# A change to a kernel

A Trainium2 kernel in Tile. Each change is traced through the code before it is run; then its result is given, and at the end why.

## The inputs

From the reference program:

~~~python
kernel_name = 'mk_flamingo_gated_d2_seqx_r4_80f387'
~~~

The reference program's inputs, by name, type and shape:

~~~text
x: float32 [8, 112, 512]
ctx_2048: float32 [8, 375, 512]
g_xattn: float32 [2]
g_ffn: float32 [2]
L0_xattn_decay: float32 []
L0_xattn_W_in: float32 [512, 512]
L0_xattn_b_in: float32 [512]
L0_xattn_W_out: float32 [512, 512]
L0_xattn_b_out: float32 [512]
L0_xattn_gamma: float32 [512]
L0_xattn_beta: float32 [512]
L0_ffn_router_w: float32 [32, 512]
L0_ffn_gate_w: float32 [32, 192, 512]
L0_ffn_up_w: float32 [32, 192, 512]
L0_ffn_down_w: float32 [32, 512, 192]
L1_xattn_W_fc: float32 [512, 512]
L1_xattn_b_fc: float32 [512]
L1_xattn_W_q: float32 [512, 512]
L1_xattn_b_q: float32 [512]
L1_xattn_W_k: float32 [512, 512]
L1_xattn_b_k: float32 [512]
L1_xattn_W_v: float32 [512, 512, 1, 1]
L1_xattn_b_v: float32 [512]
L1_ffn_w_router: float32 [2, 512]
L1_ffn_w_fc: float32 [2, 2048, 512]
L1_ffn_w_proj: float32 [2, 512, 2048]
~~~

## The kernel

This version passes the check below. Parts that the changes do not touch are left out, as marked.

~~~python
from contextlib import ExitStack
import concourse.bass as bass
import concourse.tile as tile
from concourse import mybir
from concourse.masks import make_identity
from concourse._compat import with_exitstack
F32 = mybir.dt.float32
F32R = mybir.dt.float32r
BF16 = mybir.dt.bfloat16
I32 = mybir.dt.int32
U32 = mybir.dt.uint32
AF = mybir.ActivationFunctionType
ALU = mybir.AluOpType
AX = mybir.AxisListType
P = 128
B = 8
T = 112
NTOK = B * T
D = 512
C = 4
S = 375
SP = 376
KC = 125
E0 = 32
I0 = 192
TOPK = 4
NX = 8
NH = 16
DH = 32
HID = 2048
NHC = HID // P
CAP1 = 512
PACE = 1.4
LEAD = 16
EPS = 1e-5
WROW = 2560
AUX = D + 2
TABW = 256
NXALL = 27
OOB = 1 << 20
@with_exitstack
def kernel_body(
    ctx: ExitStack,
    tc: tile.TileContext,
    x: bass.AP,
    ctxT: bass.AP,
    scal: bass.AP,
    rows: bass.AP,
# ... lines 49 to 52 left out
    w_moe: bass.AP,
    w_fc: bass.AP,
    w_q: bass.AP,
    w_k: bass.AP,
    w_v: bass.AP,
    rt2: bass.AP,
    f_fc: bass.AP,
    f_pr: bass.AP,
    out: bass.AP,
):
    nc = tc.nc
    PSUM = bass.MemoryType.PSUM
    G = nc.gpsimd
    pinned = [False]
    class Engine:
        def __init__(self, e):
            self.e = e
        def __getattr__(self, name):
            f = getattr(self.e, name)
            def call(*a, **k):
                r = f(*a, **k)
                return tc.keep_in_program_order(r) if pinned[0] else r
            return call
    V, A, PE = Engine(nc.vector), Engine(nc.scalar), Engine(nc.tensor)
    const = ctx.enter_context(tc.tile_pool(name="const", bufs=1))
    arena_p = ctx.enter_context(tc.tile_pool(name="arena", bufs=1))
    sm = ctx.enter_context(tc.tile_pool(name="sm", bufs=3))
    ps_p = ctx.enter_context(tc.tile_pool(name="ps", bufs=1, space=PSUM))
    dram = ctx.enter_context(tc.tile_pool(name="dram", bufs=1, space=bass.MemoryType.DRAM))
    F_W, R_W = 17560, 32864
    arena_f = arena_p.tile([P, F_W], F32, name="arena_f")
    arena_r = arena_p.tile([P, R_W], F32R, name="arena_r")
    def reg(off, shape, dt=F32, parts=P):
        n = 1
        for d in shape:
            n *= d
        assert off + n <= (R_W if dt == F32R else F_W), (off, shape)
        v = (arena_r if dt == F32R else arena_f)[:parts, off : off + n]
        if dt == I32:
            v = v.bitcast(dt)
        if len(shape) == 2:
            v = v.rearrange("p (a b) -> p a b", b=shape[1])
        elif len(shape) == 3:
            v = v.rearrange("p (a b c) -> p a b c", b=shape[1], c=shape[2])
        return v
    class Ring:
        def __init__(self, off, n=1, words=0):
            self.at = list(off) if isinstance(off, (list, tuple)) else [off + i * words for i in range(n)]
            self.i = 0
        def next(self, shape, dt=F32, parts=P):
            o = self.at[self.i % len(self.at)]
            self.i += 1
            return reg(o, shape, dt, parts)
    banks = ps_p.tile([P, 8, 512], F32, name="banks")
    class Banks:
        def __init__(self, *at):
            self.at = at
            self.i = 0
        def next(self):
            k = self.at[self.i % len(self.at)]
            self.i += 1
            return banks[:, k, :] if isinstance(k, int) else banks[:, k[0] : k[1] + 1, :]
    def lo_of(lo, src, hi, eng=None):
        (eng or V).tensor_tensor(lo, src, hi.bitcast(F32), ALU.subtract)
    def mm3(o, ah, al, bh, bl, start, stop):
        PE.matmul(o, ah, bh, start=start, stop=False)
        PE.matmul(o, ah, bl, start=False, stop=False)
        PE.matmul(o, al, bh, start=False, stop=stop)
    def rsqrt(o, var, n, name):
        v = sm.tile([T, n], F32, tag="rs_v", name=f"rsv_{name}")
        V.tensor_scalar(v, var, EPS, None, ALU.add)
        yi = sm.tile([T, n], I32, tag="rs_i", name=f"rsi_{name}")
# ... lines 125 to 127 left out
        t = sm.tile([T, n], F32, tag="rs_t", name=f"rst_{name}")
        for it in range(3):
            V.tensor_tensor(t, y, y, ALU.mult)
            V.tensor_tensor(t, t, v, ALU.mult)
            dst = o if it == 2 else y
            V.scalar_tensor_tensor(dst, t, 1.5, y, ALU.add, ALU.mult)
    ident = const.tile([P, P], F32, name="ident")
    make_identity(nc, ident)
    ones_bf = const.tile([T, T], BF16, name="ones_bf")
    G.memset(ones_bf, 1.0)
    tri = const.tile([T, T], BF16, name="tri")
    G.memset(tri, 1.0)
    G.affine_select(tri, tri, pattern=[[1, T]], compare_op=ALU.is_gt, fill=0.0, base=0, channel_multiplier=-1)
    iota_e = const.tile([T, E0], F32, name="iota_e")
    G.iota(iota_e, pattern=[[1, E0]], base=0, channel_multiplier=0, allow_small_or_imprecise_dtypes=True)
    tok_id = const.tile([T, B], I32, name="tok_id")
    G.iota(tok_id, pattern=[[T, B]], base=0, channel_multiplier=1)
    tw = const.tile([T, B, TOPK, 2], F32, name="tw")
    G.tensor_copy(tw[:, :, 0, 0], tok_id)
    for k in range(1, TOPK):
        G.tensor_scalar(tw[:, :, k, 0], tw[:, :, 0, 0], -float(OOB), None, ALU.add)
    scal_t = const.tile([P, 5], F32, name="scal_t")
    nc.sync.dma_start(scal_t, scal.broadcast_to([P, 5]))
    cols_t = const.tile([P, 4, C], F32, name="cols_t")
    nc.sync.dma_start(cols_t, cols)
    wx = [reg(i * 2048, [C, D], F32R) for i in range(6)]
    stage = Ring(11160)
    def load_split(src, h, l, eng):
        r = stage.next([C, D])
        nc.sync.dma_start(r, src)
        for i in range(2):
            h_, l_, r_ = h[:, 2 * i : 2 * i + 2, :], l[:, 2 * i : 2 * i + 2, :], r[:, 2 * i : 2 * i + 2, :]
            A.copy(h_, r_)
            lo_of(l_, r_, h_, eng[i])
    k_d = dram.tile([B, C, 2, P, SP], F32R, name="k_d")
    v_d = dram.tile([B, KC, 3, D], F32, name="v_d")
    cf_r, sf_r, vo_r = Ring(8768), Ring(10272), Ring(10648)
    ch_r, cl_r = Ring(12288), Ring(13792)
    sh_r, sl_r = Ring([15296, 19808]), Ring([16800, 21312])
    kk_r = Ring(18304, 2, 752)
    MM, EV = "products", "the rest"
    ctx_banks = Banks(0, 1, 2, 3)
    class Stream:
        def __init__(self, ring):
            self.ring = ring
            self.late = None
        def product(self, piece, then):
            ps = self.ring.next()
            for c in range(C):
                yield MM
                piece(ps, c)
                if c == 1:
                    yield from self.flush()
            self.late = lambda: then(ps)
        def flush(self):
            if self.late:
                yield EV
                self.late()
                self.late = None
    def ctx_batch(b):
        st = Stream(ctx_banks)
        cf = cf_r.next([C, SP])
        nc.sync.dma_start(cf, ctxT[b])
        if b == 0:
            load_split(w_fc, wx[0], wx[1], (V, V))
        yield EV
        ch, cl = ch_r.next([C, SP], F32R), cl_r.next([C, SP], F32R)
        A.copy(ch, cf)
        lo_of(cl, cf, ch, V if b == 0 else G)
        sh, sl = sh_r.next([C, SP], F32R), sl_r.next([C, SP], F32R)
        def sup(o):
            def piece(ps, c):
                mm3(ps[:, :SP], wx[0][:, c, o * P : (o + 1) * P], wx[1][:, c, o * P : (o + 1) * P],
                    ch[:, c, :], cl[:, c, :], c == 0, c == C - 1)
            def then(ps):
                sf = sf_r.next([SP])
                A.activation(sf, ps[:, :SP], AF.Relu, bias=cols_t[:, 0, o : o + 1])
                V.tensor_copy(sh[:, o, :], sf)
                lo_of(sl[:, o, :], sf, sh[:, o, :], G)
            return st.product(piece, then)
        def key(o):
            def piece(ps, c):
                mm3(ps[:, :SP], wx[2][:, c, o * P : (o + 1) * P], wx[3][:, c, o * P : (o + 1) * P],
                    sh[:, c, :], sl[:, c, :], c == 0, c == C - 1)
            def then(ps):
                kk = kk_r.next([2, SP], F32R)
                bk = cols_t[:, 2, o : o + 1]
                A.activation(kk[:, 0, :], ps[:, :SP], AF.Identity, bias=bk)
                V.scalar_tensor_tensor(kk[:, 1, :], ps[:, :SP], bk, kk[:, 0, :].bitcast(F32), ALU.add, ALU.subtract)
                nc.sync.dma_start(k_d[b, o].rearrange("s p t -> p s t").bitcast(F32), kk.bitcast(F32))
            return st.product(piece, then)
        def value(j):
            def piece(ps, c):
                mm3(ps[:KC, :], sh[:, c, j * KC : (j + 1) * KC], sl[:, c, j * KC : (j + 1) * KC],
                    wx[4][:, c, :], wx[5][:, c, :], c == 0, c == C - 1)
            def then(ps):
                vo = vo_r.next([D], parts=KC)
                A.copy(vo, ps[:KC, :])
                nc.sync.dma_start(v_d[b, :, j, :], vo)
            return st.product(piece, then)
        for o in range(C):
            yield from sup(o)
        if b == 0:
            load_split(w_k, wx[2], wx[3], (G, V))
            load_split(w_v, wx[4], wx[5], (G, G))
        for o in range(C):
            yield from key(o)
        for j in range(3):
            yield from value(j)
        yield from st.flush()
    def run(*gens):
        for g_ in gens:
            for _ in g_:
                pass
    NPRE, NFIRST = 6, 3
    run(ctx_batch(0))
    tg = const.tile([P, 5], F32, name="tg")
    A.activation(tg[:, 0:4], scal_t[:, 0:4], AF.Tanh)
    A.activation(tg[:, 4:5], scal_t[:, 4:5], AF.Sigmoid)
    one = const.tile([P, 1], F32, name="one")
    V.memset(one, 1.0)
    scan = reg(17048, [S])
    V.tensor_tensor_scan(scan, tg[:, 4:5].broadcast_to([P, S]), one.broadcast_to([P, S]), 0.0, ALU.mult, ALU.add)
    V.tensor_scalar(scan, scan, 1.0 / S, None, ALU.mult)
    csum = const.tile([P, 1], F32, name="csum")
    V.tensor_reduce(csum, scan, AX.X, ALU.add)
    mT = const.tile([P, C, B], F32, name="mT")
    cm_r = Ring(0, 2, 1504)
    chain = Banks(4, 5, 6, 7)
    junk = banks[:, 7, :S]
    for b in range(B):
        cm = cm_r.next([C, SP])
        nc.sync.dma_start(cm, ctxT[b])
        for c in range(C):
            V.tensor_tensor_reduce(junk, cm[:, c, :S], scan, 1.0, 0.0, ALU.mult, ALU.add, mT[:, c, b : b + 1])
    w_in_t = reg(3008, [C, D])
    nc.sync.dma_start(w_in_t, w_in)
    w_out_t = reg(5056, [C, D])
    nc.sync.dma_start(w_out_t, w_out)
    x_t = []
    for b in range(B):
        t = reg(13464 + b * D, [D], parts=T)
        if b < B - 1:
            nc.sync.dma_start(t, x[b * T : (b + 1) * T])
        x_t.append(t)
    summ = reg(8256, [D], parts=B)
    nc.sync.dma_start(summ, rows[:, 3].broadcast_to([B, D]))
    gb_t = reg(7104, [2, D], parts=T)
    nc.sync.dma_start(gb_t, rows[:, 0:2].broadcast_to([T, 2, D]))
    wrt_t = reg(8128, [C, E0])
    nc.sync.dma_start(wrt_t, w_rt)
    bv_t = const.tile([T, D], F32, name="bv_t")
    nc.sync.dma_start(bv_t, rows[:, 2].broadcast_to([T, D]))
    ztab = reg(13208, [2, 64, 2])
    G.memset(ztab, 0.0)
    G.memset(ztab[:, 0, :, 0], float(OOB))
    tab_d = [dram.tile([P, TABW, 2], F32, name=f"tab_d{k}") for k in range(TOPK)]
    for k in range(TOPK):
        nc.sync.dma_start(
            tab_d[k].rearrange("p (r n) t -> p r (n t)", n=64),
            ztab[:, min(k, 1)].rearrange("p n t -> p (n t)").unsqueeze(1).broadcast_to([P, TABW // 64, 128]),
        )
    nc.sync.dma_start(x_t[B - 1], x[(B - 1) * T :])
    bsum = const.tile([P, C], F32, name="bsum")
    V.tensor_scalar(bsum, cols_t[:, 3, :], csum, None, ALU.mult)
    uT = const.tile([P, C, B], F32, name="uT")
    pu = chain.next()
    for o in range(C):
        for c in range(C):
            PE.matmul(pu[:, o * B : (o + 1) * B], w_in_t[:, c, o * P : (o + 1) * P], mT[:, c, :], start=c == 0, stop=c == C - 1)
    V.tensor_tensor(
        uT, pu[:, 0 : C * B].rearrange("p (o b) -> p o b", b=B), bsum.unsqueeze(2).broadcast_to([P, C, B]), ALU.add
    )
    pz = chain.next()
    for c in range(C):
        PE.matmul(pz[:B, :], uT[:, c, :], w_out_t[:, c, :], start=c == 0, stop=c == C - 1)
    V.tensor_tensor(summ, summ, pz[:B, :], ALU.add)
    G.tensor_scalar(gb_t, gb_t, tg[:T, 0:1], None, ALU.mult)
    G.tensor_scalar(bv_t, bv_t, tg[:T, 1:2], None, ALU.mult)
    xn_d = dram.tile([NTOK, D], F32, name="xn_d")
    x2_d = dram.tile([NTOK, D], F32, name="x2_d")
    y_r = Ring(0, 4, 512)
    xn_r = Ring(2048, 4, 512)
    xnT_r = Ring(4096, 2, 448)
    oh_r = Ring(4992, 2, 256)
    cum0 = const.tile([T, B + 1, E0], BF16, name="cum0")
    V.memset(cum0[:, 0, :], 0.0)
    def stats(src, mv, name):
        st = sm.tile([T, 6], F32, tag="st", name=f"st{name}")
        V.bn_stats(st, src)
        V.bn_aggr(mv, st)
    def scales(mv, n, name):
        rs = sm.tile([T, n], F32, tag="rs", name=f"rs{name}")
        rsqrt(rs, mv[:, :, 1], n, name)
        nm = sm.tile([T, n], F32, tag="nm", name=f"nm{name}")
        V.scalar_tensor_tensor(nm, mv[:, :, 0], -1.0, rs, ALU.mult, ALU.mult)
        return rs, nm
    def route(b0, n, pl):
        bs = slice(b0, b0 + n)
        o_ = 5504 + b0 // 2 % 2 * 80
        mx8, ix8 = reg(o_, [n, 8], parts=T), reg(o_ + 16, [n, 8], I32, parts=T).bitcast(U32)
        idf, wts, pos = [reg(o_ + 32 + 8 * i, [n, TOPK], parts=T) for i in range(3)]
        blk, adr = [reg(o_ + 56 + 8 * i, [n, TOPK], I32, parts=T) for i in range(2)]
        for i in range(n):
            V.max(mx8[:, i, :], pl[:, i, :])
            V.max_index(ix8[:, i, :], mx8[:, i, :], pl[:, i, :])
        V.tensor_copy(idf, ix8[:, :, 0:TOPK])
        oh = oh_r.next([n * TOPK, E0], parts=T)
        V.tensor_tensor(
            oh,
# ... lines 338 to 341 left out
        mask = sm.tile([T, n, E0], BF16, tag="mask", name=f"mask_{b0}")
# ... lines 343 to 348 left out
        PE.matmul(pp, ones_bf, cum0[:, bs, :].rearrange("p t e -> p (t e)"), start=False, stop=True)
        V.tensor_tensor(wts, mx8[:, :, 0:TOPK], mx8[:, :, 0:1].broadcast_to([T, n, TOPK]), ALU.subtract)
        A.activation(wts, wts, AF.Exp)
        oh4 = oh.rearrange("p (t k) e -> p t k e", k=TOPK)
# ... lines 353 to 360 left out
        ws = sm.tile([T, n], F32, tag="ws", name=f"ws_{b0}")
# ... lines 362 to 373 left out
    for g in range(2):
        mv = const.tile([T, 4, 2], F32, name=f"mva_{g}")
        for i in range(4):
            stats(x_t[4 * g + i], mv[:, i, :], f"a_{g}_{i}")
        rs = const.tile([T, 4], F32, name=f"rsa_{g}")
        rsqrt(rs, mv[:, :, 1], 4, f"a{g}")
        nm = const.tile([T, 4], F32, name=f"nma_{g}")
        V.scalar_tensor_tensor(nm, mv[:, :, 0], -1.0, rs, ALU.mult, ALU.mult)
        x_sc.append((rs, nm))
    for g in range(2):
        rs, nm = x_sc[g]
        mv2 = sm.tile([T, 4, 2], F32, tag="mv", name=f"mvb_{g}")
        pys = []
        for i in range(4):
            b = 4 * g + i
            y = y_r.next([D], parts=T)
            A.activation(y, x_t[b], AF.Identity, bias=nm[:, i : i + 1], scale=rs[:, i : i + 1])
            py = chain.next()[:T, :]
            PE.matmul(py, ident[:B, b : b + 1].broadcast_to([B, T]), summ, start=True, stop=False)
            PE.matmul(py, ident[:T, :T], y, start=False, stop=True)
            stats(py, mv2[:, i, :], f"b_{b}")
            G.tensor_tensor(x_t[b], x_t[b], gb_t[:, 1, :], ALU.add)
            pys.append(py)
        rs2, nm2 = scales(mv2, 4, f"b{g}")
        mv3 = sm.tile([T, 4, 2], F32, tag="mv", name=f"mvc_{g}")
        xns = []
        for i in range(4):
            b = 4 * g + i
            xn = xn_r.next([D], parts=T)
            A.activation(xn, pys[i], AF.Identity, bias=nm2[:, i : i + 1], scale=rs2[:, i : i + 1])
            (G if i % 2 == 0 else V).tensor_tensor(xn, xn, gb_t[:, 0, :], ALU.mult)
            V.tensor_tensor(x_t[b], x_t[b], xn, ALU.add)
            stats(x_t[b], mv3[:, i, :], f"c_{b}")
            xns.append(xn)
        rs3, nm3 = scales(mv3, 4, f"c{g}")
        for r in range(2):
            pl = None
            for i in range(2 * r, 2 * r + 2):
                b = 4 * g + i
                xn = xns[i]
                A.activation(xn, x_t[b], AF.Identity, bias=nm3[:, i : i + 1], scale=rs3[:, i : i + 1])
                nc.sync.dma_start(xn_d[b * T : (b + 1) * T], xn)
                nc.sync.dma_start(x2_d[b * T : (b + 1) * T], x_t[b])
                pt = chain.next()
                for c in range(C):
                    PE.transpose(pt[:, c * T : (c + 1) * T], xn[:, c * P : (c + 1) * P], ident[:T, :T])
                xnT = xnT_r.next([C * T])
                A.copy(xnT, pt[:, : C * T])
                if pl is None:
                    pl = chain.next()[:T, 0 : 2 * E0].rearrange("p (t e) -> p t e", e=E0)
                for c in range(C):
                    PE.matmul(pl[:, i % 2, :], xnT[:, c * T : (c + 1) * T], wrt_t[:, c, :], start=c == 0, stop=c == C - 1)
            route(4 * g + 2 * r, 2, pl)
    tabr = reg(13464, [TOPK, 2 * E0])
    for k in range(TOPK):
        nc.sync.dma_start(tabr[:, k, :], tab_d[k][:, 0:E0].rearrange("p n t -> p (n t)"))
    tab = const.tile([P, TABW, 2], F32, name="tab")
    sidx = const.tile([P, E0], I32, name="sidx")
    gidx = const.tile([P, E0], I32, name="gidx")
    def indices(t, si, gi):
        V.tensor_copy(si, t[:, :, 0])
        V.tensor_scalar(gi, t[:, :, 0], float(NTOK - 1), None, ALU.min)
    V.tensor_reduce(tab[:, 0:E0, :].rearrange("p n t -> p (n t)"), tabr.rearrange("p k n -> p n k"), AX.X, ALU.add)
    indices(tab[:, 0:E0, :], sidx, gidx)
    for b in range(1, NFIRST):
        run(ctx_batch(b))
    pcnt = chain.next()[:1, 0:E0]
    PE.matmul(pcnt, ones_bf[:, 0:1], cum0[:, B, :], start=True, stop=True)
    xbi = const.tile([1, E0], I32, name="xbi")
    V.tensor_scalar(xbi, pcnt, 1.0, -1.0, ALU.max, ALU.add)
    V.tensor_scalar(xbi, xbi, 7, None, ALU.arith_shift_right)
    xb = const.tile([1, E0], F32, name="xb")
    V.tensor_copy(xb, xbi)
    inc = const.tile([1, E0], F32, name="inc")
    V.tensor_tensor_scan(inc, one[0:1].broadcast_to([1, E0]), xb, 0.0, ALU.mult, ALU.add)
    le = reg(4096, [NXALL, E0], parts=1)
    V.tensor_tensor(
        le,
        inc.unsqueeze(1).broadcast_to([1, NXALL, E0]),
        iota_e[0:1, 0:NXALL].unsqueeze(2).broadcast_to([1, NXALL, E0]),
        ALU.is_le,
    )
    ex_f = const.tile([1, NXALL + 1], F32, name="ex_f")
    V.tensor_reduce(ex_f[:, 0:NXALL], le, AX.X, ALU.add)
    V.tensor_scalar(ex_f[:, NXALL : NXALL + 1], inc[:, E0 - 1 : E0], float(NX), -float(NX), ALU.max, ALU.add)
    cx_f = const.tile([1, NXALL], F32, name="cx_f")
    V.tensor_tensor(le, le, xb.unsqueeze(1).broadcast_to([1, NXALL, E0]), ALU.mult)
    V.tensor_reduce(cx_f, le, AX.X, ALU.add)
    V.tensor_tensor(cx_f, iota_e[0:1, 0:NXALL], cx_f, ALU.subtract)
    none = const.tile([1, NXALL], F32, name="none")
    V.tensor_scalar(none, ex_f[:, 0:NXALL], float(E0), 7.0, ALU.is_ge, ALU.mult)
# ... lines 465 to 468 left out
    eid = const.tile([1, NXALL + 1], I32, name="eid")
    V.tensor_copy(eid, ex_f)
    cid = const.tile([1, NXALL], I32, name="cid")
    V.tensor_copy(cid, cx_f)
    tabx = reg(13720, [TOPK, 2 * (TABW - E0)])
    for k in range(TOPK):
        nc.sync.dma_start(tabx[:, k, :], tab_d[k][:, E0:TABW].rearrange("p n t -> p (n t)"))
    V.tensor_reduce(tab[:, E0:TABW, :].rearrange("p n t -> p (n t)"), tabx.rearrange("p k n -> p n k"), AX.X, ALU.add)
    tx = const.tile([P, NX, 2], F32, name="tx")
    for i in range(NX):
        col = nc.vector.value_load(cid[0:1, i : i + 1], min_val=E0, max_val=TABW - 1)
        V.tensor_copy(tx[:, i : i + 1, :], tab[:, bass.ds(col, 1), :])
    sidx_x = const.tile([P, NX], I32, name="sidx_x")
    gidx_x = const.tile([P, NX], I32, name="gidx_x")
    indices(tx, sidx_x, gidx_x)
    raw_r = Ring([11160, 0, 1280, 2560, 3840, 12440, 13720, 15000, 16280])
    xg_r, sg_r, h_r, yo_r = Ring(5824, 2, 512), Ring(6848, 2, 192), Ring(7232, 2, 256), Ring(7744, 2, 512)
    ws_r = Ring(19808, 2, 5120)
    xh_r, xl_r = Ring(30048, 2, 512), Ring(31072, 2, 512)
    hh_r, hl_r = Ring(32096, 2, 256), Ring(32608, 2, 128)
    turn_banks, prod_banks = Banks(4, 5), Banks((0, 1), (2, 3))
    ctx_banks.at = (6, 7)
    sh_r.at, sl_r.at = [15296], [16800]
    def moe_block(blk, iv=None):
        ra, rb = raw_r.next([1280]), raw_r.next([1280])
        if iv is not None:
            rv = nc.sync.value_load(eid[0:1, bass.ds(iv + NX, 1)], min_val=0, max_val=E0 - 1)
            src = w_moe[bass.ds(rv, 1)].rearrange("o p w -> (o p) w")
            col = nc.vector.value_load(cid[0:1, bass.ds(iv + NX, 1)], min_val=E0, max_val=TABW - 1)
            tcol = const.tile([P, 1, 2], F32, name="tcol")
            V.tensor_copy(tcol, tab[:, bass.ds(col, 1), :])
            scol = const.tile([P, 1], I32, name="scol")
            gcol = const.tile([P, 1], I32, name="gcol")
            indices(tcol, scol, gcol)
            wcol = tcol[:, 0, 1:2]
        elif blk < E0:
            src = w_moe[blk]
            gcol, scol, wcol = gidx[:, blk : blk + 1], sidx[:, blk : blk + 1], tab[:, blk, 1:2]
        else:
            i = blk - E0
            rv = nc.sync.value_load(eid[0:1, i : i + 1], min_val=0, max_val=E0 - 1)
            src = w_moe[bass.ds(rv, 1)].rearrange("o p w -> (o p) w")
            gcol, scol, wcol = gidx_x[:, i : i + 1], sidx_x[:, i : i + 1], tx[:, i, 1:2]
        nc.sync.dma_start(ra, src[:, 0:1280])
        nc.sync.dma_start(rb, src[:, 1280:2560])
        ws = ws_r.next([5120], F32R)
        wh, wl = ws[:, 0:2560], ws[:, 2560:5120]
        A.copy(wh[:, 0:1280], ra)
        lo_of(wl[:, 0:1280], ra, wh[:, 0:1280])
        A.copy(wh[:, 1280:2560], rb)
        lo_of(wl[:, 1280:2048], rb[:, 0:768], wh[:, 1280:2048])
        lo_of(wl[:64, 2048:2560], rb[:64, 768:1280], wh[:64, 2048:2560], G)
        xg = xg_r.next([D])
        G.indirect_dma_start(
# ... lines 523 to 528 left out
        A.copy(xh, pt)
        lo_of(xl, pt, xh)
        pg = prod_banks.next()
        for c in range(C):
# ... lines 533 to 543 left out
        A.copy(hh, ph[:, : 2 * P])
        lo_of(hl, ph[:, 0:P], hh[:, 0:P])
        V.tensor_tensor(hh[64:128, P : 2 * P], ph[64:128, P : 2 * P], hh[64:128, P : 2 * P].bitcast(F32), ALU.subtract)
        py = pg[:, 1, :]
        mm3(py, hh[:, 0:P], hl, wh[:, 1536:2048], wl[:, 1536:2048], True, False)
# ... lines 549 to 551 left out
        A.activation(yo, py, AF.Copy, scale=wcol)
# ... lines 553 to 556 left out
    for blk in range(E0 + NX):
        moe_block(blk)
    for b in range(NFIRST, NPRE):
        run(ctx_batch(b))
    n_more = nc.values_load(eid[0:1, NXALL : NXALL + 1], min_val=0, max_val=NXALL - NX)
    with tc.For_i(0, n_more) as iv:
        moe_block("x", iv)
    NT4 = 4 * T
    n2_r = Ring(12580)
    xTh, xTl = reg(12288, [C, NT4], F32R), reg(14080, [C, NT4], F32R)
    rh, rl = reg(15872, [C, NT4], F32R), reg(17664, [C, NT4], F32R)
    for b in range(B):
        nc.sync.dma_start(x_t[b], x2_d[b * T : (b + 1) * T])
    def layernorm(xn, xt, name):
        st = sm.tile([T, 6], F32, tag="st", name=f"st{name}")
        V.bn_stats(st, xt)
        mv = sm.tile([T, 2], F32, tag="mv1", name=f"mv{name}")
        V.bn_aggr(mv, st)
        rs = sm.tile([T, 1], F32, tag="rs1", name=f"rs{name}")
        rsqrt(rs, mv[:, 1:2], 1, name)
        V.tensor_scalar(xn, xt, mv[:, 0:1], rs, ALU.subtract, ALU.mult)
    q_d = dram.tile([B, 2, P, C * T], F32R, name="q_d")
    wq = [reg(27904, [C, D], F32R), reg(29952, [C, D], F32R)]
    refT = reg(10788, [C, NT4])
    ref_banks = Banks(4, 5, 6, 7)
    SC = DH ** -0.5
    bq_t = const.tile([P, C], F32, name="bq_t")
    def ref_q(g):
        st = Stream(ref_banks)
        if g == 0:
            stage = reg(3072, [C, D])
            nc.sync.dma_start(stage, w_q)
            A.activation(stage, stage, AF.Copy, scale=-SC)
            V.tensor_scalar(bq_t, cols_t[:, 1, :], -SC, None, ALU.mult)
            A.copy(wq[0], stage)
            lo_of(wq[1], stage, wq[0])
        for i in range(4):
            yield EV
            b = 4 * g + i
            xn = n2_r.next([D], parts=T)
            layernorm(xn, x_t[b], f"n2_{b}")
            yield MM
            pt = ref_banks.next()
            for c in range(C):
                PE.transpose(pt[:, c * T : (c + 1) * T], xn[:, c * P : (c + 1) * P], ident[:T, :T])
            yield EV
            ptv = pt[:, : C * T].rearrange("p (c t) -> p c t", t=T)
            hi = xTh[:, :, i * T : (i + 1) * T]
            A.copy(hi, ptv)
            lo_of(xTl[:, :, i * T : (i + 1) * T], ptv, hi)
            G.tensor_tensor(x_t[b], x_t[b], bv_t, ALU.add)
        qq = reg(12288, [8, C * T], F32R)
        def ref(o):
            def piece(ps, c):
                mm3(ps[:, :NT4], wx[0][:, c, o * P : (o + 1) * P], wx[1][:, c, o * P : (o + 1) * P],
                    xTh[:, c, :], xTl[:, c, :], c == 0, c == C - 1)
            def then(ps):
                A.activation(refT[:, o, :], ps[:, :NT4], AF.Relu, bias=cols_t[:, 0, o : o + 1])
                V.tensor_copy(rh[:, o, :], refT[:, o, :])
                lo_of(rl[:, o, :], refT[:, o, :], rh[:, o, :])
            return st.product(piece, then)
        def query(o):
            def piece(ps, c):
                mm3(ps[:, :NT4], wq[0][:, c, o * P : (o + 1) * P], wq[1][:, c, o * P : (o + 1) * P],
                    rh[:, c, :], rl[:, c, :], c == 0, c == C - 1)
            def then(ps):
                bq = bq_t[:, o : o + 1]
                psv = ps[:, :NT4].rearrange("p (i t) -> p i t", t=T)
                qh, ql = qq[:, 0:4, o * T : (o + 1) * T], qq[:, 4:8, o * T : (o + 1) * T]
                A.activation(qh, psv, AF.Identity, bias=bq)
                V.scalar_tensor_tensor(ql, psv, bq, qh.bitcast(F32), ALU.add, ALU.subtract)
            return st.product(piece, then)
        for o in range(C):
            yield from ref(o)
        for o in range(C):
            yield from query(o)
        yield from st.flush()
        for i in range(4):
            nc.sync.dma_start(q_d[4 * g + i].rearrange("s p t -> p s t").bitcast(F32), qq[:, i : i + 5 : 4, :].bitcast(F32))
        for i in range(4):
            b = 4 * g + i
            yield MM
            prf = ref_banks.next()
            for c in range(C):
                PE.transpose(prf[:T, c * P : (c + 1) * P], refT[:, c, i * T : (i + 1) * T], ident)
            yield EV
            V.scalar_tensor_tensor(x_t[b], prf[:T, :], tg[:T, 1:2], x_t[b], ALU.mult, ALU.add)
    vb_r = Ring(0, 2, 1536)
    ks_r, qs_r = Ring(19808, 3, 1504), Ring(24320, 2, 1792)
    pe_r, pT_r = Ring(3072, 4, 376), Ring(4576, 6, 336)
    aT_r, t1_r = Ring(6592, 1, 448), Ring(7040)
    n3_r, ax_r = Ring(7552, 2, 512), Ring(8576, 2, AUX)
    rt2_t = reg(9604, [2, D], parts=T)
    NHB = B * NH
    s_banks, a_banks = Banks(0, 1, 2), Banks(3, 4, 5)
    cur = {}
    def load_b(b):
        qs = qs_r.next([4 * C * T], F32R, parts=96)
        G.dma_start(qs[0:32], q_d[b, 0].rearrange("(r j) t -> r (j t)", j=4))
        G.dma_start(qs[32:96], q_d[b].rearrange("s (r j) t -> (s r) (j t)", j=4))
        vb = vb_r.next([3, D], parts=KC)
        nc.sync.dma_start(vb, v_d[b])
        cur["b", b] = (qs.rearrange("p (j c t) -> p j c t", c=C, t=T), vb, sm.tile([T, C, 4], F32, tag="ssum", name=f"ssum_{b}"))
    def load_k(g):
        ks = ks_r.next([4 * SP], F32R, parts=96)
        kb = k_d[g // C, g % C]
        G.dma_start(ks[0:64], kb.rearrange("s (r j) t -> (s r) (j t)", j=4))
        G.dma_start(ks[64:96], kb[0].rearrange("(r j) t -> r (j t)", j=4))
        cur["k", g] = ks.rearrange("p (j t) -> p j t", t=SP)
    def score(h):
        b, c, j = h // NH, h // 4 % C, h % 4
        ps = s_banks.next()
        PE.matmul(ps[:T, :SP], cur["b", b][0][:, j, c, :], cur["k", h // 4][:, j, :], start=True, stop=True)
        cur["s", h] = ps
    def row_max(h):
        nmx = sm.tile([T, 1], F32, tag="nmx", name=f"nmx_{h}")
        V.tensor_reduce(nmx, cur["s", h][:T, :S], AX.X, ALU.min)
        cur["m", h] = nmx
    def prob(h):
        b, c, j = h // NH, h // 4 % C, h % 4
        pe = pe_r.next([S], parts=T)
        A.activation(pe, cur["s", h][:T, :S], AF.Exp, bias=cur["m", h], scale=-1.0, accum_out=cur["b", b][2][:, c, j : j + 1])
        cur["e", h] = pe
    def turn(h):
        pt = a_banks.next()
        for n in range(3):
            PE.transpose(pt[:KC, n * T : (n + 1) * T], cur["e", h][:, n * KC : (n + 1) * KC], ident[:T, :T])
        cur["u", h] = pt
    def fetch(h):
        pT = pT_r.next([3 * T], parts=KC)
        (V.tensor_copy if h % 8 in (1, 4, 6) else A.copy)(pT, cur["u", h][:KC, : 3 * T])
        cur["t", h] = pT
    def values(g):
# ... lines 690 to 702 left out
    def keep(g):
        b, c = g // C, g % C
        if c == 0:
            cur["a", b] = aT_r.next([C * T])
        A.copy(cur["a", b][:, c * T : (c + 1) * T], cur["o", g][:, 0:T])
    cum = const.tile([T, B + 1, 2], BF16, name="cum")
    V.memset(cum[:, 0, :], 0.0)
    def close(b):
# ... lines 711 to 714 left out
        V.reciprocal(ssum, ssum)
        yield
        t1 = t1_r.next([NH, DH], parts=T)
        V.tensor_tensor(
            t1,
# ... lines 720 to 724 left out
        V.scalar_tensor_tensor(x_t[b], t1, tg[:T, 1:2], x_t[b], ALU.mult, ALU.add)
        yield
        xn = n3_r.next([D], parts=T)
        layernorm(xn, x_t[b], f"n3_{b}")
        ax = ax_r.next([AUX], parts=T)
        G.tensor_copy(ax[:, :D], x_t[b])
        G.tensor_copy(ax[:, D + 1 : D + 2].bitcast(I32), tok_id[:, b : b + 1])
        yield from [None] * 4
        l2 = sm.tile([T, 2], F32, tag="l2", name=f"l2_{b}")
        for e in range(2):
            V.tensor_tensor_reduce(t1, xn, rt2_t[:, e, :], 1.0, 0.0, ALU.mult, ALU.add, l2[:, e : e + 1])
        mx = sm.tile([T, 1], F32, tag="mx2", name=f"mx2_{b}")
        V.tensor_tensor(mx, l2[:, 0:1], l2[:, 1:2], ALU.max)
        ex = sm.tile([T, 2], F32, tag="ex2", name=f"ex2_{b}")
        V.tensor_scalar(ex, l2, mx, None, ALU.subtract)
        m2 = sm.tile([T, 2], BF16, tag="m2", name=f"m2_{b}")
        V.tensor_tensor(m2[:, 1:2], l2[:, 1:2], l2[:, 0:1], ALU.is_gt)
        V.tensor_tensor(m2[:, 0:1], l2[:, 1:2], l2[:, 0:1], ALU.is_le)
        V.tensor_tensor(cum[:, b + 1, :], cum[:, b, :], m2, ALU.add)
        yield from [None] * 3
        es = sm.tile([T, 1], F32, tag="es2", name=f"es2_{b}")
        A.activation(ex, ex, AF.Exp, accum_out=es)
        pc = a_banks.next()
        PE.matmul(pc[:T, 0:2], tri, m2, start=True, stop=False)
        PE.matmul(pc[:T, 0:2], ones_bf, cum[:, b, :], start=False, stop=True)
        yield
        V.reciprocal(es, es)
        V.tensor_scalar(ax[:, D : D + 1], es, tg[:T, 3:4], None, ALU.mult)
        s2 = sm.tile([T, 2], F32, tag="s2", name=f"s2_{b}")
        V.tensor_tensor(s2, pc[:T, 0:2], m2, ALU.mult)
        s3 = sm.tile([T, 1], F32, tag="s3", name=f"s3_{b}")
        V.tensor_tensor(s3, s2[:, 0:1], s2[:, 1:2], ALU.add)
        s4 = sm.tile([T, 1], F32, tag="s4", name=f"s4_{b}")
        V.scalar_tensor_tensor(s4, s3, float(CAP1), m2[:, 1:2], ALU.is_ge, ALU.max)
        su = sm.tile([T, 1], I32, tag="su", name=f"su_{b}")
        V.scalar_tensor_tensor(su, s4, float(CAP1), s3, ALU.mult, ALU.add)
        G.indirect_dma_start(x3_d[:, :], bass.IndirectOffsetOnAxis(ap=su.bitcast(U32), axis=0), xn, None)
        G.indirect_dma_start(ax_d[:, :], bass.IndirectOffsetOnAxis(ap=su.bitcast(U32), axis=0), ax, None)
    class Filler:
        def __init__(self, *gens):
            self.gens = list(gens)
            self.kind = None
            self.done = 0
            self.step()
        def step(self):
            while self.gens:
                self.kind = next(self.gens[0], None)
                if self.kind is not None:
                    return
                self.gens.pop(0)
                self.done += 1
            self.kind = None
        def go(self, kind):
            if self.kind == kind:
                self.step()
        def until(self, n):
            while self.done < n and self.kind is not None:
                self.step()
    NS1 = 2 * CAP1
    NS1X = NS1 + NTOK - CAP1
    x3_d = dram.tile([NS1X, D], F32, name="x3_d")
    ax_d = dram.tile([NS1X, AUX], F32, name="ax_d")
    zaux = reg(1536, [AUX])
    G.memset(zaux, 0.0)
    G.memset(zaux[:, D + 1 : D + 2].bitcast(I32), OOB)
    run(ref_q(0))
    nc.sync.dma_start(
        x3_d.rearrange("(p r) d -> p r d", p=P),
# ... lines 793 to 798 left out
    nc.sync.dma_start(rt2_t, rt2.broadcast_to([T, 2, D]))
    ctx_banks.at = ref_banks.at = (6, 7)
    cf_r, sf_r, vo_r = Ring(10788), Ring(12292), Ring(12668)
    pinned[0] = True
    fill = Filler(ref_q(1), *[ctx_batch(b) for b in range(NPRE, B)])
    closing = []
    load_b(0)
# ... lines 806 to 813 left out
    for h in range(NHB + 4):
# ... lines 815 to 823 left out
        if 0 < h <= NHB:
            fetch(h - 1)
        fill.go(EV)
        if h % 4 == 1 and h > 4:
            values(h // 4 - 1)
# ... lines 829 to 836 left out
        if h % NH == 3 and h > 4:
            closing.append(close(h // NH - 1))
        for g_ in closing[:]:
            if next(g_, MM) == MM:
                closing.remove(g_)
        pace += PACE
        while pace >= 1:
            fill.go(MM)
            pace -= 1
    pinned[0] = False
    run(*closing)
    NTB = CAP1 // P
    x3_banks, hid_banks = Banks(6, 7), Banks(4, 5)
    fg_r, fr_r = Ring([4096, 22528, 8192, 0]), Ring(0, 3, 1024)
    gx = [[reg(12288 + (2 * e + i) * 2048, [C, CAP1], F32R) for i in range(2)] for e in range(2)]
    a1_r, a2_r, o_r = Ring(3072, 2, 512), Ring(4096, 2, 512), Ring(7168, 2, 512)
    ah_r, al_r = Ring(20480, 2, 512), Ring(21504, 2, 512)
    x3_r, axg_r = Ring(5120, 4, 512), Ring(8704, 4, AUX)
    def xT_load(row, gh, gl, name):
        xg = x3_r.next([D])
        nc.sync.dma_start(xg, x3_d[row])
        pt = x3_banks.next()
        for c in range(C):
            PE.transpose(pt[:, c * P : (c + 1) * P], xg[:, c * P : (c + 1) * P], ident)
        ptv = pt.rearrange("p (c t) -> p c t", t=P)
        A.copy(gh, ptv)
        lo_of(gl, ptv, gh)
    def ffn(e, gh, gl, py, name):
        n = len(py) * P
        for hg in range(NHC // 2):
            fg = fg_r.next([4, 1024], F32R)
            fw = fr_r.next([1024])
            sf_, sp_ = (f_fc[e, hg], f_pr[e, hg]) if isinstance(e, int) else (
                f_fc[bass.ds(e, 1), hg].rearrange("o p a b c -> (o p) a b c"), f_pr[bass.ds(e, 1), hg].rearrange("o p a b -> (o p) a b"))
            nc.sync.dma_start(fw, sf_.rearrange("p a b c -> p (a b c)"))
            A.copy(fg[:, 0, :], fw)
            lo_of(fg[:, 1, :], fw, fg[:, 0, :])
            pw = fr_r.next([1024])
            nc.sync.dma_start(pw, sp_.rearrange("p a b -> p (a b)"))
            A.copy(fg[:, 2, :], pw)
            lo_of(fg[:, 3, :], pw, fg[:, 2, :])
            for i in range(2):
                hc = hg * 2 + i
# ... lines 880 to 889 left out
                V.tensor_copy(ah, a2)
                lo_of(al, a2, ah)
                for tb, py_ in enumerate(py):
                    s_ = slice(tb * P, (tb + 1) * P)
                    mm3(py_, ah[:, s_], al[:, s_],
                        fg[:, 2, i * D : (i + 1) * D], fg[:, 3, i * D : (i + 1) * D], hc == 0, hc == NHC - 1)
    def emit(row, py_):
        axg = axg_r.next([AUX])
        nc.sync.dma_start(axg, ax_d[row])
        o_t = o_r.next([D])
        V.scalar_tensor_tensor(o_t, py_, axg[:, D : D + 1], axg[:, :D], ALU.mult, ALU.add)
        G.indirect_dma_start(
            out[:, :], bass.IndirectOffsetOnAxis(ap=axg[:, D + 1 : D + 2].bitcast(U32), axis=0), o_t, None,
            bounds_check=NTOK - 1, oob_is_err=False,
        )
# ... lines 905 to 909 left out
        py = [banks[:, tb, :] for tb in range(NTB)]
# ... lines 911 to 915 left out
    nb = const.tile([1, 2], I32, name="nb")
    nf = const.tile([1, 2], F32, name="nf")
# ... lines 918 to 931 left out
def _pack(inputs):
    import numpy as np
    g = {k: np.asarray(v) for k, v in inputs.items()}
    def wT(w):
        w = w.reshape(D, D)
        return np.ascontiguousarray(w.T.reshape(C, P, D).transpose(1, 0, 2))
    def by_dim(w):
        return w.reshape(C, 4, DH, -1).swapaxes(1, 2).reshape(w.shape)
    a = {}
    a["x"] = np.ascontiguousarray(g["x"].reshape(NTOK, D))
    cx = g["ctx_2048"][:, ::-1, :].transpose(0, 2, 1).reshape(B, C, P, S).transpose(0, 2, 1, 3)
    cT = np.zeros((B, P, C, SP), cx.dtype)
    cT[..., :S] = cx
    a["ctxT"] = cT
    sc = np.empty((1, 5), np.float32)
    sc[0, 0:2] = g["g_xattn"]
# ... lines 948 to 976 left out
def kernel(**inputs):
# ... lines 978 to 984 left out
    for name, a in _pack(inputs).items():
        arrays[f"in_{name}_dram"] = a
        args.append(nc.dram_tensor(f"in_{name}_dram", a.shape, _mybir.dt.from_np(a.dtype), kind="ExternalInput").ap())
    args.append(nc.dram_tensor("out_0_dram", (NTOK, D), _mybir.dt.float32, kind="ExternalOutput").ap())
# ... lines 989 to 993 left out
~~~

## The check

Each version is built for the chip and then run in the instruction-level simulator with its race detector on. The run must end, and the outputs must be finite and agree with the reference within bounds. A version can fail by a data race, a semaphore race, a deadlock, NaN or inf, wrong values, a read of memory that it has not written, or a refusal by the build. The simulator fills memory that was never written with NaN and refuses most reads of bytes that still belong to an earlier tile. Tile gives a tile its slot at its first write; tiles of one tag take their slots in the order in which the code first writes them, while other ready work may be reordered; a deadlock over slots is found when the kernel is built.

## Change 1, to the kernel above

~~~diff
--- before.py
+++ after.py
@@ -152,9 +152,11 @@
     nc.sync.dma_start(cols_t, cols)
     wx = [reg(i * 2048, [C, D], F32R) for i in range(6)]
     stage = Ring(11160)
-    def load_split(src, h, l, eng):
+    def load(src):
         r = stage.next([C, D])
         nc.sync.dma_start(r, src)
+        return r
+    def split(r, h, l, eng):
         for i in range(2):
             h_, l_, r_ = h[:, 2 * i : 2 * i + 2, :], l[:, 2 * i : 2 * i + 2, :], r[:, 2 * i : 2 * i + 2, :]
             A.copy(h_, r_)
@@ -162,7 +164,7 @@
     k_d = dram.tile([B, C, 2, P, SP], F32R, name="k_d")
     v_d = dram.tile([B, KC, 3, D], F32, name="v_d")
     cf_r, sf_r, vo_r = Ring(8768), Ring(10272), Ring(10648)
-    ch_r, cl_r = Ring(12288), Ring(13792)
+    ch_r, cl_r = Ring([12288, 22816]), Ring([13792, 24320])
     sh_r, sl_r = Ring([15296, 19808]), Ring([16800, 21312])
     kk_r = Ring(18304, 2, 752)
     MM, EV = "products", "the rest"
@@ -184,16 +186,20 @@
                 yield EV
                 self.late()
                 self.late = None
-    def ctx_batch(b):
-        st = Stream(ctx_banks)
-        cf = cf_r.next([C, SP])
-        nc.sync.dma_start(cf, ctxT[b])
-        if b == 0:
-            load_split(w_fc, wx[0], wx[1], (V, V))
-        yield EV
+    def ctx_split(cf, lo_eng):
         ch, cl = ch_r.next([C, SP], F32R), cl_r.next([C, SP], F32R)
         A.copy(ch, cf)
-        lo_of(cl, cf, ch, V if b == 0 else G)
+        lo_of(cl, cf, ch, lo_eng)
+        return ch, cl
+    def ctx_batch(b, parts=None):
+        st = Stream(ctx_banks)
+        early = parts is not None
+        if not early:
+            cf = cf_r.next([C, SP])
+            nc.sync.dma_start(cf, ctxT[b])
+            yield EV
+            parts = ctx_split(cf, G)
+        ch, cl = parts
         sh, sl = sh_r.next([C, SP], F32R), sl_r.next([C, SP], F32R)
         def sup(o):
             def piece(ps, c):
@@ -202,7 +208,10 @@
             def then(ps):
                 sf = sf_r.next([SP])
                 A.activation(sf, ps[:, :SP], AF.Relu, bias=cols_t[:, 0, o : o + 1])
-                V.tensor_copy(sh[:, o, :], sf)
+                if early:
+                    A.activation(sh[:, o, :], ps[:, :SP], AF.Relu, bias=cols_t[:, 0, o : o + 1])
+                else:
+                    V.tensor_copy(sh[:, o, :], sf)
                 lo_of(sl[:, o, :], sf, sh[:, o, :], G)
             return st.product(piece, then)
         def key(o):
@@ -213,7 +222,12 @@
                 kk = kk_r.next([2, SP], F32R)
                 bk = cols_t[:, 2, o : o + 1]
                 A.activation(kk[:, 0, :], ps[:, :SP], AF.Identity, bias=bk)
-                V.scalar_tensor_tensor(kk[:, 1, :], ps[:, :SP], bk, kk[:, 0, :].bitcast(F32), ALU.add, ALU.subtract)
+                if early:
+                    kf = sf_r.next([SP])
+                    A.activation(kf, ps[:, :SP], AF.Identity, bias=bk)
+                    lo_of(kk[:, 1, :], kf, kk[:, 0, :], G)
+                else:
+                    V.scalar_tensor_tensor(kk[:, 1, :], ps[:, :SP], bk, kk[:, 0, :].bitcast(F32), ALU.add, ALU.subtract)
                 nc.sync.dma_start(k_d[b, o].rearrange("s p t -> p s t").bitcast(F32), kk.bitcast(F32))
             return st.product(piece, then)
         def value(j):
@@ -227,9 +241,7 @@
             return st.product(piece, then)
         for o in range(C):
             yield from sup(o)
-        if b == 0:
-            load_split(w_k, wx[2], wx[3], (G, V))
-            load_split(w_v, wx[4], wx[5], (G, G))
+        yield None
         for o in range(C):
             yield from key(o)
         for j in range(3):
@@ -240,7 +252,6 @@
             for _ in g_:
                 pass
     NPRE, NFIRST = 6, 3
-    run(ctx_batch(0))
     tg = const.tile([P, 5], F32, name="tg")
     A.activation(tg[:, 0:4], scal_t[:, 0:4], AF.Tanh)
     A.activation(tg[:, 4:5], scal_t[:, 4:5], AF.Sigmoid)
@@ -252,17 +263,29 @@
     csum = const.tile([P, 1], F32, name="csum")
     V.tensor_reduce(csum, scan, AX.X, ALU.add)
     mT = const.tile([P, C, B], F32, name="mT")
-    cm_r = Ring(0, 2, 1504)
+    cm_r = Ring(0, 3, 1504)
     chain = Banks(4, 5, 6, 7)
     junk = banks[:, 7, :S]
+    first = []
+    r_fc = load(w_fc)
     for b in range(B):
         cm = cm_r.next([C, SP])
         nc.sync.dma_start(cm, ctxT[b])
+        if b == 0:
+            split(r_fc, wx[0], wx[1], (V, V))
+        if b < NFIRST:
+            first.append(ctx_batch(b, ctx_split(cm, V)))
         for c in range(C):
             V.tensor_tensor_reduce(junk, cm[:, c, :S], scan, 1.0, 0.0, ALU.mult, ALU.add, mT[:, c, b : b + 1])
-    w_in_t = reg(3008, [C, D])
+        if b == 1:
+            split(load(w_k), wx[2], wx[3], (G, V))
+            while next(first[0]):
+                pass
+        if b == 4:
+            split(load(w_v), wx[4], wx[5], (G, G))
+    w_in_t = reg(4512, [C, D])
     nc.sync.dma_start(w_in_t, w_in)
-    w_out_t = reg(5056, [C, D])
+    w_out_t = reg(6560, [C, D])
     nc.sync.dma_start(w_out_t, w_out)
     x_t = []
     for b in range(B):
@@ -270,11 +293,11 @@
         if b < B - 1:
             nc.sync.dma_start(t, x[b * T : (b + 1) * T])
         x_t.append(t)
-    summ = reg(8256, [D], parts=B)
+    summ = reg(9760, [D], parts=B)
     nc.sync.dma_start(summ, rows[:, 3].broadcast_to([B, D]))
-    gb_t = reg(7104, [2, D], parts=T)
+    gb_t = reg(8608, [2, D], parts=T)
     nc.sync.dma_start(gb_t, rows[:, 0:2].broadcast_to([T, 2, D]))
-    wrt_t = reg(8128, [C, E0])
+    wrt_t = reg(9632, [C, E0])
     nc.sync.dma_start(wrt_t, w_rt)
     bv_t = const.tile([T, D], F32, name="bv_t")
     nc.sync.dma_start(bv_t, rows[:, 2].broadcast_to([T, D]))
@@ -401,7 +424,7 @@
             b = 4 * g + i
             xn = xn_r.next([D], parts=T)
             A.activation(xn, pys[i], AF.Identity, bias=nm2[:, i : i + 1], scale=rs2[:, i : i + 1])
-            (G if i % 2 == 0 else V).tensor_tensor(xn, xn, gb_t[:, 0, :], ALU.mult)
+            V.tensor_tensor(xn, xn, gb_t[:, 0, :], ALU.mult)
             V.tensor_tensor(x_t[b], x_t[b], xn, ALU.add)
             stats(x_t[b], mv3[:, i, :], f"c_{b}")
             xns.append(xn)
@@ -435,8 +458,7 @@
         V.tensor_scalar(gi, t[:, :, 0], float(NTOK - 1), None, ALU.min)
     V.tensor_reduce(tab[:, 0:E0, :].rearrange("p n t -> p (n t)"), tabr.rearrange("p k n -> p n k"), AX.X, ALU.add)
     indices(tab[:, 0:E0, :], sidx, gidx)
-    for b in range(1, NFIRST):
-        run(ctx_batch(b))
+    run(*first)
     pcnt = chain.next()[:1, 0:E0]
     PE.matmul(pcnt, ones_bf[:, 0:1], cum0[:, B, :], start=True, stop=True)
     xbi = const.tile([1, E0], I32, name="xbi")
@@ -488,7 +510,7 @@
     hh_r, hl_r = Ring(32096, 2, 256), Ring(32608, 2, 128)
     turn_banks, prod_banks = Banks(4, 5), Banks((0, 1), (2, 3))
     ctx_banks.at = (6, 7)
-    sh_r.at, sl_r.at = [15296], [16800]
+    ch_r.at, cl_r.at, sh_r.at, sl_r.at = [12288], [13792], [15296], [16800]
     def moe_block(blk, iv=None):
         ra, rb = raw_r.next([1280]), raw_r.next([1280])
         if iv is not None:
~~~

### Trace

1. Hunks in order.
- `load_split` becomes `load` and `split`; `stage` is still one slot, arena_f 11160..13208.
- `ch_r`, `cl_r` get second slots at arena_r 22816 and 24320, 1504 words each.
- `ctx_split` calls `ch_r.next` and `cl_r.next` eagerly; `ctx_batch(b, parts)` skips load and split when `early`.
- Early `sup`: ScalarE writes `sh[:, o, :]` from PSUM.
- Early `key`: new `kf` from `sf_r` (10272), GpSimd writes `kk[:, 1, :]`.
- The `w_k`, `w_v` loads leave `ctx_batch`; `yield None` follows the `sup` loop.
- `run(ctx_batch(0))` is removed.
- `cm_r` has 3 slots (0..4512); weights split in the loop; `first` holds three generators; `w_in_t` 4512, `w_out_t` 6560.
- `summ` 9760, `gb_t` 8608, `wrt_t` 9632.
- The `xn` multiply is always on VectorE.
- `run(*first)` replaces batches 1, 2.
- `ch_r.at`, `cl_r.at` shrink to one slot before the MoE.

2. How order arises. `arena_f` and `arena_r` are single tiles, and `Ring.next` is plain Python that returns a view. Tile orders overlapping accesses in traced order, so a read gets what the last traced write left. There is no slot release that would hold a ring write back for a reader traced later.

3. The `cm` loop by hand. A generator body runs only at `next`, but the argument `ctx_split(cm, V)` runs at the `append`.
- b=0: `cm` at 0; `split(r_fc, ...)` fills `wx[0]`, `wx[1]`; `ch_r.i`=0 gives ch 12288, cl 13792, filled from `ctxT[0]`.
- b=1: `cm` at 1504; ch 22816, cl 24320, from `ctxT[1]`. Then `load(w_k)`, and `while next(first[0])` traces `sup` of batch 0.
- b=2: `cm` at 3008; `ch_r.i`=2, `2 % 2`=0, so ch 12288, cl 13792 are overwritten with `ctxT[2]`.
- b=4: `w_v` split. b=7: `cm` slot 1, only the `mT` reduce.

4. Does batch 2's split destroy `ch`, `cl` of batch 0 before they are read? Outside `ctx_split`, only `sup` reads them: `ch[:, c, :], cl[:, c, :]`. The `while` loop continues over the non-empty strings `MM`, `EV` and stops at `yield None`. By then all four `product` calls have traced their four `piece` calls. Only `self.late` of `sup(3)` is pending, and it reads `ps`, not `ch`. All 48 matmuls are traced at b=1, before the b=2 write, so Tile's write-after-read dependency holds the overwrite back. Batch 1 keeps 22816/24320 and batch 2 keeps 12288/13792 until `run(*first)`; no further `ch_r.next` comes before `ctx_batch(NFIRST)`.

5. Does the pending PSUM result of `sup(3)` survive? `ctx_banks = Banks(0, 1, 2, 3)` gives banks 0, 1, 2, 3 to `sup(0..3)`; bank 3 waits. Between b=1 and `run(*first)` the printed code uses `junk = banks[:, 7, :S]` and `chain = Banks(4, 5, 6, 7)`. In `route` the line that defines `pp` is left out. On resumption `key(0)` takes bank 0 with `start=c == 0`, so bank 3 is read by the flush before `key(3)` takes it.

6. Does `key(0)` read `sh[:, 3, :]` before it is written? `product` runs `piece(ps, 0)`, `piece(ps, 1)`, then `if c == 1: yield from self.flush()`, which traces `then` of `sup(3)`; `piece(ps, 3)` comes after it. Chunks 0..2 were flushed in `sup(1..3)`. Likewise `value(0)` reads only `sh`, `sl`, complete by then.

7. `sh_r` slots. The `next` calls run at each generator's first step: batch 0 gets 15296/16800 at b=1, batch 1 gets 19808/21312, and batch 2 gets 15296/16800 only once `run` has exhausted batch 0. 21312+1504=22816, 22816+1504=24320, 24320+1504=25824, below `R_W` 32864: the new slots abut and do not overlap. `kk_r` is 18304..19808. `ws_r` covers 19808..30048, which includes the new slots, but its first write is traced after `run(*first)`, and the `.at` reset sends batches 3 onwards to 12288/13792.

8. The single `stage` slot. `load(w_fc)`, its split at b=0, `load(w_k)` with its split at b=1, `load(w_v)` with its split at b=4: each load follows the previous split in trace. `wx[2..3]` and `wx[4..5]` are first read in `key` and `value`, at `run(*first)`, after both splits. `wx[0..1]` are written at b=0 and read at b=1.

9. The new arena_f map. `cm` 0..4512, `w_in_t` 4512..6560, `w_out_t` 6560..8608, `gb_t` 8608..9632, `wrt_t` 9632..9760, `summ` 9760..10272, `sf` 10272..10648, `vo` 10648..11160, `stage` to 13208. No two overlap. Do the later rings hit live data? `y_r` 0..2048, `xn_r` 2048..4096, `xnT_r` 4096..4992, `oh_r` 4992..5504 and the route scratch 5504..5664 lie over `cm` and `w_in_t`, last read by the `mT` reduces and the `pu` matmuls, both traced earlier. `gb_t`, `wrt_t`, `summ` lie above 8608. `cf_r` at 8768..10272 covers them, but the next `cf` write is in batch 3, after the MoE blocks, when their readers in the `g` loop are done.

10. `sf_r` shared by `sf` and `kf`. One slot; each `then` writes it on ScalarE and GpSimd reads it in `lo_of` in the same `then`, so the next write is ordered after that read. Nothing lives in it across the pause.

11. Legality. `lo_of(kk[:, 1, :], kf, kk[:, 0, :], G)` has three SBUF operands; the Trainium skill, "PSUM — Partial Sum Buffer", states that GpSimd cannot touch PSUM, and the copy into `kf` keeps `ps` away from it. Early readers of `ps` are all ScalarE. An activation from PSUM into an F32R view is the form of `A.activation(kk[:, 0, :], ...)`; the new one differs only in `AF.Relu`, and whether the builder treats that differently is not shown. `sl` is `sf` minus whatever `sh` holds, so the pair sums to `sf` under either engine's rounding; `kf - kk[:, 0, :]` equals the old `(ps + bk) - kk[:, 0, :]`. `A.copy(ch, cm)` reads all `SP` columns, which the DMA of `ctxT[b]` writes, padding zero from `_pack`.

12. `yield None` in the late batches. `run` ignores yielded values, so batches 3..5 are complete. Batches 6 and 7 go through `Filler`: `fill = Filler(ref_q(1), *[ctx_batch(b) for b in range(NPRE, B)])`. Its `step` has `self.kind = next(self.gens[0], None)`, `if self.kind is not None: return`, then `self.gens.pop(0)`. A yielded `None` is indistinguishable from exhaustion. The `yield None` is unconditional, not under `if early`.
- Batch 6: load, split, `sup(0..3)`, then `None`: popped, `done` becomes 2.
- Batch 7: the same, `done` becomes 3, `kind` is `None`.
`key` and `value` are never traced for b=6 and b=7.

13. The consequence. The only writers are `nc.sync.dma_start(k_d[b, o]...` in `key` and `nc.sync.dma_start(v_d[b, :, j, :], vo)` in `value`. `k_d[6]`, `k_d[7]`, `v_d[6]`, `v_d[7]` are never written. `load_b(b)` reads `v_d[b]` and `load_k(g)` reads `k_d[g // C, g % C]`, groups 24..31. Their calls are in left-out lines, but `NHB = B * NH`=128 heads need all eight batches. The DMA reads bytes of a partly written DRAM tile that no earlier tile owned, so they carry the NaN fill.

14. Weighing. Steps 3 to 11 close, and no access is left unordered. The fault of steps 12 and 13 is certain on every schedule. The bytes are unwritten rather than held by another tile, so the NaN fill is expected to show as NaN in the scores of batch 6; a refusal of the unwritten read itself is the second possibility. The forecast is NaN.

Verdict before the run: it produces NaN or inf (chance of passing: 3 in 100).

### Result

The version produced NaN or inf.

~~~text
NonfiniteError: v_d_96 has 192000 nan elements, 100%
~~~

## Trying a fix

Steps 12 and 13 found it. The 192000 elements are KC * 3 * D = 125 * 3 * 512, one whole `v_d[b]`, unwritten as step 13 says. The pause must reach only the early batches, which `while next(first[0])` and `run` drive, never `Filler`.

~~~diff
--- before.py
+++ after.py
@@ -242,5 +242,6 @@
         for o in range(C):
             yield from sup(o)
-        yield None
+        if early:
+            yield None
         for o in range(C):
             yield from key(o)
~~~

Batches 6 and 7 now yield only `MM` and `EV`, so `Filler` traces their `key` and `value` parts and every `k_d` and `v_d` slice is written. Batch 0 still pauses after `sup`. The patch adds no memory and no step to batches 3 to 7, whose sequence of yields is again that of the passing kernel. The remaining risk is a fault hidden so far, such as a left-out line of `route` that uses a PSUM bank held over the pause. Chance of passing: 93 in 100.

The patched version passed the check.

The run confirms that the one guarded line is enough: batches 6 and 7 now write their keys and values, and the outputs agree with the reference. The risk named over `route` did not show. The patched version was not run on a chip. The patch cures the fault and gives up nothing of the change: `if early:` keeps the pause that `while next(first[0])` needs. The run does not prove the other hunks one by one.

## Why change 1 failed

The rule comes from the code: for `Filler.step` a `None` from `next(self.gens[0], None)` means the end of a generator, and `self.gens.pop(0)` follows. Before the change `ctx_batch` yielded only `MM` and `EV`, so each generator was popped only when it had finished. A chip would be harmed by the failing version too: its code omits the keys and values of two batches, so attention there would use stale DRAM bytes (not run).

The trace in hindsight. Steps 12 and 13 decided it, and they hold. Three side remarks do not: step 6 says `value(0)` reads only `sh` and `sl`, while it also reads `wx[4]` and `wx[5]` (step 8 covers them), step 13 let the DMA carry the NaN fill into `ks` and `vb` and on through `score(96)`, and step 14 expected the NaN to show in the scores. The result settles the doubt in step 14: the unwritten read is reported as NaN, not as a read of unwritten memory, and on `v_d` itself, likely at the load in `load_b`. Step 13 rested on left-out calls of `load_b` and `load_k`. Step 5 left the definition of `pp` open, and step 11 left open whether the builder takes `AF.Relu` from PSUM into an F32R view. The patched version keeps those lines, and it passes the check.

To carry over. When a change adds a `yield` to a generator that traces instructions, check every driver of that generator. A driver that uses `next(g, None)` and tests the result for `None` takes a yielded `None` for the end and drops all that the generator would still have traced.
